# A change to a kernel

A Trainium2 kernel in raw Bass. Each change is traced through the code before it is run; then its result is given, and at the end why.

## The inputs

From the reference program:

~~~python
kernel_name = 'mk_metaformer_d1_conv_nhwc256_r4_3808c6'
~~~

The reference program's inputs, by name, type and shape:

~~~text
x: float32 [4, 32, 32, 64]
L0_conv_ln_g: float32 [64]
L0_conv_ln_b: float32 [64]
L0_conv_in_proj_w: float32 [256, 64]
L0_conv_conv_w: float32 [128, 4]
L0_conv_conv_b: float32 [128]
L0_conv_x_proj_w: float32 [36, 128]
L0_conv_dt_proj_w: float32 [128, 4]
L0_conv_dt_proj_b: float32 [128]
L0_conv_A_log: float32 [128, 16]
L0_conv_D: float32 [128]
L0_conv_out_proj_w: float32 [64, 128]
L0_conv_proj_w: float32 [64, 64]
L0_conv_proj_b: float32 [64]
L0_conv_skip_scale: float32 [1]
L0_ffn_gate_w: float32 [64, 8]
L0_ffn_gate_b: float32 [8]
L0_ffn_w1: float32 [8, 64, 256]
L0_ffn_b1: float32 [8, 256]
L0_ffn_w2: float32 [8, 256, 64]
L0_ffn_b2: float32 [8, 64]
~~~

## The kernel

This version passes the check below. Parts that the changes do not touch are left out, as marked.

~~~python
from contextlib import ExitStack
import concourse.bass as bass
from concourse import mybir
ALU = mybir.AluOpType
ACT = mybir.ActivationFunctionType
AX = mybir.AxisListType.X
F32 = mybir.dt.float32
BF16 = mybir.dt.bfloat16
I32 = mybir.dt.int32
P = 128
B, H, W, C = 4, 32, 32, 64
L = H * W
T = L // P
DI = 2 * C
N = 16
R = 4
TAPS = 4
HALF = 512
E, F = 8, 256
CAP = (B * L * 5 // 4 + E - 1) // E
ET = CAP // P
LN_C_EPS, LN_EPS = 1e-6, 1e-5
HX = C + E
CHUNKS = [(e, k0, k1) for e in range(E) for k0, k1 in ((0, 3), (3, ET))]
BLOCKS = 2 * E
BAR = 2.0 ** 100
R_RES, R_PRB, R_ID, ROW = C, 2 * C, 2 * C + 1, 2 * C + 2
LT = 2
LW = LT * P
UNITS = [(b, 0, T) for b in range(B - 1)] + [(B - 1, 0, T - LT), (B - 1, T - LT, LT)]
V = len(UNITS)
LAST, CARRY = V - 1, V - 2
NOWHERE = 1 << 20
CSLOTS = 4
class Chain:
    def __init__(self, eng, sem, turn, steps):
        self.eng, self.sem, self.base, self.steps, self.n = eng, sem, turn * steps, steps, 0
    def __call__(self, ins):
        self.n += 1
        assert self.n <= self.steps
        ins.then_inc(self.sem, 1)
        self.eng.wait_ge(self.sem, self.base + self.n)
    def end(self):
        assert self.n == self.steps, (self.n, self.steps)
def metaformer_layer(nc, x, ln_g, ln_b, in_proj_w, conv_w, conv_b, x_proj_w, dt_proj_w, dt_proj_b, A_log,
# ... lines 46 to 49 left out
    slots_dram = nc.dram_tensor("slots", (E * CAP, ROW), F32, kind="Internal").ap()
    bc_rows = nc.dram_tensor("bc_rows", (B, 2 * N, L), F32, kind="Internal").ap()
    with ExitStack() as ctx:
        def sb(name, shape, dt=F32):
            return ctx.enter_context(nc.sbuf_tensor(name, shape, dt))
        def sem(name):
            return ctx.enter_context(nc.semaphore(name))
        Bp = ctx.enter_context(nc.psum_tensor("Bp", [P, L], F32))
        Cp = ctx.enter_context(nc.psum_tensor("Cp", [P, L], F32))
        Yp = ctx.enter_context(nc.psum_tensor("Yp", [P, L], F32))
        M0 = ctx.enter_context(nc.psum_tensor("M0", [P, HALF], F32))
        M1 = ctx.enter_context(nc.psum_tensor("M1", [P, HALF], F32))
# ... lines 62 to 93 left out
        ggw = sb("ggw", [C, E])
# ... lines 95 to 108 left out
        PW = sb("PW", [C + 1, C])
# ... lines 110 to 129 left out
        bs = sb("bs", [P, 25, T])
        y2 = sb("y2", [P, T, C])
        sq = sb("sq", [P, T, C])
# ... lines 133 to 135 left out
        bT = sb("bT", [C + 1, L])
# ... lines 137 to 140 left out
        earlier = sb("earlier", [P, E, T], BF16)
# ... lines 142 to 145 left out
        def within(buf, start, *dims):
            size = 1
            for d in dims:
                size *= d
            flat = buf[:, :, :].rearrange("p a l -> p (a l)")[:, start:start + size]
            names = "abcd"[:len(dims)]
            if len(dims) == 1:
                return flat
            return flat.rearrange(f"p ({' '.join(names)}) -> p {' '.join(names)}",
                                  **{k: d for k, d in zip(names[1:], dims[1:])})
# ... lines 156 to 171 left out
        def four(buf):
            return buf.rearrange("p (n l) -> p n l", n=4)
# ... lines 174 to 187 left out
            sem, "dt_tr dt_ev dt_mm dt_ready g_half g_rel g_raw".split())
        n_sum, n_xm, n_sq, n_var, n_rstd, n_root, n_z = map(sem, "n_sum n_xm n_sq n_var n_rstd n_root n_z".split())
        (f_tr, f_top, f_mx, f_xcr, f_mz, f_zr, f_silu, f_gate, f_bc, f_row, f_dt, f_am, f_abs, f_exp, f_one, f_ln, f_sq, f_less, f_high, f_pick, f_delta, f_dus, f_du) = map(sem, (
             "f_tr f_top f_mx f_xcr f_mz f_zr f_silu f_gate f_bc f_row "
             "f_dt f_am f_abs f_exp f_one f_ln f_sq f_less f_high f_pick f_delta f_dus f_du").split())
        s_mul, s_dA, s_scan, s_pP, s_sum, s_hl = map(sem, "s_mul s_dA s_scan s_pP s_sum s_hl".split())
        (b_yg, b_op, b_sq, b_y2, b_var, b_rs, b_n2, b_tr, b_n2T, b_pr, b_t1, b_tr3, b_h3T, b_lg, b_cg, b_var3, b_rs3,
         b_lgt, b_h3, b_ld, b_ex, b_oh, b_base, b_acc, b_pos, b_prb, b_ids, b_idx, b_dve, b_dve2, b_dve3, b_res,
         b_sent) = map(sem, (
             "b_yg b_op b_sq b_y2 b_var b_rs b_n2 b_tr b_n2T b_pr b_t1 b_tr3 b_h3T b_lg b_cg b_var3 b_rs3 "
             "b_lgt b_h3 b_ld b_ex b_oh b_base b_acc b_pos b_prb b_ids b_idx b_dve b_dve2 b_dve3 b_res b_sent").split())
        fill_done, w1_zero, bars = sem("fill_done"), sem("w1_zero"), sem("bars")
        b_hx, d_tr, d_xT, d_up, d_hid, d_dn, d_dve, d_diff, d_fin, d_out = map(
            sem, "b_hx d_tr d_xT d_up d_hid d_dn d_dve d_diff d_fin d_out".split())
        e_in = [sem(f"e_in{e}") for e in range(E)]
        e_out = [sem(f"e_out{i}") for i in range(2)]
        e_zero, e_tr, e_xT, e_up, e_h0, e_h1, e_dn, e_y, e_yo, e_dve, e_diff = map(sem, (
            "e_zero e_tr e_xT e_up e_h0 e_h1 e_dn e_y e_yo e_dve e_diff").split())
        def at(buf, b):
            return buf[:, b % 2, :]
        def at_half(buf, b, q):
            return buf[:, b % 2, q * HALF:(q + 1) * HALF]
        def at_tiles(buf, b):
            return buf[:, bass.ds(b, 1), :, :].rearrange("p b t c -> p (b t) c")
        def over(col, n):
            return col.unsqueeze(2).broadcast_to([P, col.shape[1], n])
        def last(v):
            return v == LAST
        def mixer_bank(v):
            return Cp[:, 0:HALF] if last(v) else M0[:, :]
        def turn_bank(v, q):
            if last(v):
                return Yp[:, 0:HALF]
            return (M1, M0 if v == CARRY else M1)[q][:, :]
        def ring(q):
            return (N * LAST - 3 + q) % 3
        def span(v):
            return slice(UNITS[v][1] * P, (UNITS[v][1] + UNITS[v][2]) * P)
        HB = [slice(0, HALF), slice(HALF, L)]
        def whole(v):
            return UNITS[v][2] > T // 2
        def pieces(v):
            c = span(v)
            return [slice(max(c.start, h.start), min(c.stop, h.stop)) for h in HB if max(c.start, h.start) < min(c.stop, h.stop)]
        def quad(v, q):
            return max(0, min(4, UNITS[v][2] - 4 * q))
        def quads(v):
            return sum((UNITS[i][2] + 3) // 4 for i in range(v))
        def sent(v):
            return 16 + 16 * sum(UNITS[i][2] for i in range(v))
        def rows(v):
            return rows_[:, v % 2]
        def work(i, nt):
            return M0[:, i * T * E:i * T * E + nt * E].rearrange("p (t e) -> p t e", e=E)
        def column(i, nt):
            return M0[:, 6 * T * E + i * T:6 * T * E + i * T + nt]
        def tiles(psum, n, k=T):
            return psum.rearrange("p (t c) -> p t c", t=k)[:, :, 0:n]
        def bank(f, stage, q):
            if stage == "norm":
                return (M0, M1)[q][:, :]
            return (M1 if (stage, q) == ("conv", 0) else M0)[:, :]
        block = ctx.enter_context(nc.Block())
        @block.sync
        def _(sp):
            sp.dma_start(xs_in[:, 0], x_dram[0]).then_inc(x_first, 16)
            for dst, src in ((wi[:, :, :], in_proj_w.rearrange("(h p) c -> p h c", p=P)), (cw[:, :], conv_w)):
                sp.dma_start(dst, src).then_inc(w_first, 16)
            for dst, src in ((gcol[:, :], ln_g.unsqueeze(1)), (bcol[:, :], ln_b.unsqueeze(1)),
                             (cb[:, :], conv_b.unsqueeze(1))):
                sp.dma_start(dst, src).then_inc(w_cols, 16)
            for dst, src in ((dtw[:, :], dt_proj_w), (xdt[:, :], x_proj_w[0:R, :]),
                             (xbc[:, :], x_proj_w[R:R + 2 * N, :]), (dtb[:, :], dt_proj_b.unsqueeze(1))):
                sp.dma_start(dst, src).then_inc(w_dt, 16)
            sp.dma_start(xs_in[:, 1:B], x_dram[1:B].rearrange("b p t c -> p b t c")).then_inc(x_rest, 16)
            for dst, src in ((alog[:, :], A_log), (Dcol[:, :], D.unsqueeze(1)),
# ... lines 264 to 266 left out
                             (b1r[:, :], b1.rearrange("e (h f) -> (e h) f", h=2))):
                sp.dma_start(dst, src).then_inc(w_in, 16)
            def late():
                for dst, src in ((w1s[0:C, :, :], w1.rearrange("e c f -> c e f")),
                                 (w2s[:, :, :, :], w2.rearrange("e (h f) c -> f e h c", h=2)),
                                 (b2s[:, :, :], b2.unsqueeze(0).broadcast_to([P, E, C])), (b2z[C:HX, :], b2)):
                    sp.dma_start(dst, src).then_inc(late_in, 16)
            def store_rows(s):
                sp.wait_ge(f_row, 2 * s + 2)
                sp.dma_start(bc_rows[s], bcs[0:2 * N, s % 2, :]).then_inc(bc_stored, 16)
            def bring_B(v, n):
                k, b, c = N * v + n, UNITS[v][0], span(v)
                if k >= CSLOTS:
                    sp.wait_ge(s_mul, k - CSLOTS + 1)
                sp.dma_start(bsb[:, k % CSLOTS, c], bc_rows[b, n:n + 1, c].broadcast_to([P, c.stop - c.start])
                             ).then_inc(b_in[k % CSLOTS], 16)
            def bring_C(v, n):
                k, b, c = N * v + n, UNITS[v][0], span(v)
                if k >= CSLOTS:
                    sp.wait_ge(s_pP, k - CSLOTS + 1)
                sp.dma_start(csb[:, k % CSLOTS, c], bc_rows[b, N + n:N + n + 1, c].broadcast_to([P, c.stop - c.start])
                             ).then_inc(c_in[k % CSLOTS], 16)
            def store_residual(v):
                b, t0, nt = UNITS[v]
                sp.wait_ge(b_t1, v + 1)
                sp.dma_start(out_dram[b, :, t0:t0 + nt, :], rows(v)[:, 0:nt, R_RES:R_RES + C]).then_inc(b_res, 16)
            def bring_four(q, which):
                b, c = UNITS[LAST][0], span(LAST)
                dst, sems, r = ((rows_B[q], qb_in, 4 * q), (rows_C[q], qc_in, N + 4 * q))[which]
                sp.dma_start(dst, bc_rows[b, r:r + 4, c].unsqueeze(0).broadcast_to([P, 4, LW])).then_inc(sems[q], 16)
# ... lines 297 to 380 left out
            def scan(v, n):
                k, c = N * v + n, span(v)
                pool.wait_ge(c_in[k % CSLOTS], 16 * (k // CSLOTS + 1))
                pool.wait_ge(s_scan, k + 1)
                if k >= 4:
                    pool.wait_ge(s_sum, k - 3)
                po.tensor_tensor(prod[:, k % 4, c], h[:, k % 3, c], csb[:, k % CSLOTS, c], ALU.mult).then_inc(s_pP, 1)
            def front(f, n):
                if n == 10:
                    pool.wait_ge(f_ln, f + 1)
                    po.tensor_tensor(tabs[:, :], yt_free[:, :], tabs[:, :], ALU.subtract).then_inc(f_less, 1)
                if n == 11:
                    po.tensor_tensor(trel[:, :], trel[:, :], ex[:, :], ALU.add).then_inc(f_high, 1)
                if n == 13:
                    pool.wait_ge(f_pick, f + 1)
                    pool.wait_ge(f_high, f + 1)
                    if f >= 2:
                        pool.wait_ge(s_dA, N * (f - 1))
                    po.tensor_tensor(at(delta, f), trel[:, :], tabs[:, :], ALU.subtract).then_inc(f_delta, 1)
                if n == 14:
                    pool.wait_ge(f_delta, f + 1)
                    po.tensor_tensor(te[:, :], at(delta, f), at(u, f), ALU.mult).then_inc(f_dus, 1)
            def back(v, n):
                b, t0, nt = UNITS[v]
                if n == 13:
                    if v:
                        m = UNITS[v - 1][2]
                        pool.wait_ge(b_pos, v)
                        po.tensor_tensor(earlier[:, :, 0:m], earlier[:, :, 0:m], oh[:, :, 0:m], ALU.add).then_inc(b_acc, 1)
                    if not last(v):
                        if v >= 2:
                            pool.wait_ge(b_sent, sent(v - 1))
                        po.tensor_copy(rows(v)[:, 0:nt, R_ID:R_ID + 1].bitcast(I32),
                                       ids[:, b, t0:t0 + nt].unsqueeze(2)).then_inc(b_ids, 1)
            def scatter(v, t0, t1):
                if t0 == 0:
                    pool.wait_ge(b_sent, sent(v))
                pool.wait_ge(b_idx, v + 1)
                pool.wait_ge(b_h3, v + 1)
                pool.wait_ge(b_prb, v + 1)
                pool.wait_ge(b_ids, v + 1)
                for t in range(t0, t1):
                    po.indirect_dma_start(slots_dram[:, :], bass.IndirectOffsetOnAxis(ap=slot[:, v % 2, t:t + 1], axis=0),
                                          rows(v)[:, t, :], None, bounds_check=last_slot,
                                          oob_is_err=False).then_inc(b_sent, 16)
# ... lines 426 to 439 left out
            def products(p):
                k, w = N * LAST + 2 * p, slice(p % 2 * 2 * LW, (p % 2 + 1) * 2 * LW)
                buf = h[:, ring(p // 2), w]
                pool.wait_ge(qc_in[p // 2], 16)
                pool.wait_ge(s_scan, k + 2)
                po.tensor_tensor(buf, buf, rows_C[p // 2].rearrange("p n l -> p (n l)")[:, w], ALU.mult).then_inc(s_pP, 2)
# ... lines 446 to 466 left out
        def _(act):
            ac = nc.scalar
            def act_set():
                ac.preload_act_table_set("natural_log_exp_and_others")
            def front(f, n):
# ... lines 472 to 517 left out
                if n in (11, 12):
                    q = n - 11
                    act.wait_ge(f_mz, 2 * f + q + 1)
                    if f >= 2:
                        act.wait_ge(b_yg, f - 1)
                    ac.activation(at_half(sz, f, q), M0[:, :], ACT.Copy).then_inc(f_zr, 1)
                if n == 12 and f == B - 1:
                    act.drain()
# ... lines 526 to 531 left out
            def decay(v, n):
                k, c = N * v + n, span(v)
                if k >= 3:
                    act.wait_ge(s_scan, k - 2)
                ac.activation(dA[:, k % 3, c], at(delta, UNITS[v][0])[:, c], ACT.Exp, scale=aneg[:, n:n + 1]).then_inc(s_dA, 1)
            def decay_last(n):
                q = n // 4
                if q < 3:
                    act.wait_ge(s_scan, N * LAST - 2 + q)
                else:
                    act.wait_ge(s_scan, N * LAST + 4)
                ac.activation(dA[:, ring(q), n % 4 * LW:(n % 4 + 1) * LW], at(delta, B - 1)[:, span(LAST)], ACT.Exp,
                              scale=aneg[:, n:n + 1]).then_inc(s_dA, 1)
            def carry(n):
                k = N * CARRY + n
                act.wait_ge(s_scan, k + 1)
                ac.activation(hl[:, n:n + 1], h[:, k % 3, span(CARRY).stop - 1:span(CARRY).stop], ACT.Copy).then_inc(s_hl, 1)
            def inverse_root(o, nt):
                ac.activation(bs[:, o + 1, 0:nt], bs[:, o, 0:nt], ACT.Ln, scale=1.0 / C, bias=eps5[:, 0:1])
                act.drain()
                return ac.activation(bs[:, o + 2, 0:nt], bs[:, o + 1, 0:nt], ACT.Exp, scale=-0.5)
            def back(v, n):
                nt = UNITS[v][2]
                if n == 2:
                    act.wait_ge(b_op, v + 1)
                    ac.activation(sq[:, 0:nt, :], tiles(mixer_bank(v)[:, 0:nt * C], C, nt), ACT.Square).then_inc(b_sq, 1)
                    if v < CARRY:
                        ac.activation(y2[:, 0:nt, :], tiles(M0[:, 0:nt * C], C, nt), ACT.Copy).then_inc(b_y2, 1)
                if n == 3:
                    act.wait_ge(b_var, v + 1)
                    inverse_root(0, nt).then_inc(b_rs, 1)
                    if v < CARRY:
                        act.drain()
                        for t in range(nt):
                            ins = ac.activation(n2[:, t, 0:C], y2[:, t, :], ACT.Copy, scale=bs[:, 2, t:t + 1])
                        ins.then_inc(b_n2, 1)
                if n in (5, 6) and quad(v, n - 5):
                    q, w = n - 5, quad(v, n - 5) * P
                    act.wait_ge(b_tr, quads(v) + q + 1)
                    ac.activation(bT[:, q * HALF:q * HALF + w], turn_bank(v, q)[0:C + 1, 0:w], ACT.Copy).then_inc(b_n2T, 1)
                if n in (8, 9) and quad(v, n - 8):
                    q, w = n - 8, quad(v, n - 8) * P
                    act.wait_ge(b_tr3, quads(v) + q + 1)
                    ac.activation(bT[0:C, q * HALF:q * HALF + w], turn_bank(v, q)[0:C, 0:w], ACT.Copy).then_inc(b_h3T, 1)
                if n in (10, 11) and quad(v, n - 10):
                    q, m = n - 10, quad(v, n - 10)
                    act.wait_ge(b_lg, quads(v) + q + 1)
                    src = tiles(turn_bank(v, q)[:, 0:m * C], C, m)
                    ac.activation(sq[:, 4 * q:4 * q + m, :], src, ACT.Square)
                    ac.activation(cg[:, 4 * q:4 * q + m, :], src, ACT.Copy).then_inc(b_cg, 1)
                if n == 13:
                    act.wait_ge(b_var3, v + 1)
                    inverse_root(10, nt).then_inc(b_rs3, 1)
                if n == 14:
                    act.wait_ge(b_ld, v + 1)
                    ac.activation(lex[:, 0:nt, :], ld[:, 0:nt, :], ACT.Exp).then_inc(b_ex, 1)
                if n == 15 and not last(v):
                    act.wait_ge(b_oh, v + 1)
                    ac.activation(bs[:, 23, 0:nt], bs[:, 21, 0:nt], ACT.Copy, scale=-float(CAP),
                                  bias=float(E * CAP)).then_inc(b_base, 1)
                if n == (15 if v == CARRY else 13) and not last(v):
                    act.drain()
                    if v >= 2:
                        act.wait_ge(b_sent, sent(v - 1))
                    for t in range(nt):
                        ins = ac.activation(rows(v)[:, t, 0:C], cg[:, t, :], ACT.Copy, scale=bs[:, 12, t:t + 1])
                    ins.then_inc(b_h3, 1)
            act_set()
            act.wait_ge(n_xm, 1)
            ac.activation(squares[:, 0:T, :], fz[:, 0], ACT.Square).then_inc(n_sq, 1)
            act.wait_ge(n_var, 1)
            act.wait_ge(pool_init, 3)
# ... lines 604 to 631 left out
            ins.then_inc(f_ln, 1)
            ac.activation(te[:, :], ex[:, :], ACT.Square, scale=0.5 ** 0.5).then_inc(f_sq, 1)
            for q in range(2):
                act.wait_ge(f_mz, q + 1)
# ... lines 636 to 639 left out
            ac.activation(pwT[:, :], M0[0:C, 0:C], ACT.Copy)
            ac.activation(b1c[:, :], M0[:, C:C + 2 * E], ACT.Copy).then_inc(w_ev, 1)
            act.drain()
            ac.activation(aneg[:, :], aneg[:, :], ACT.Copy, scale=-1.0)
            act.drain()
            def other_roots():
                act.wait_ge(w_mm, 1)
                ac.activation(woT[:, :], M0[:, 128:192], ACT.Copy)
                ac.activation(ggw[:, :], M0[0:C, 192:192 + E], ACT.Copy)
                ac.activation(PW[:, :], M0[0:C + 1, 256:256 + C], ACT.Copy).then_inc(w_ready, 1)
                act.wait_ge(n_var, 2)
                ac.activation(fs[:, 3, T:B * T], fs[:, 2, T:B * T], ACT.Ln, scale=(1.0 + LN_EPS) / C, bias=in_eps[:, :])
                act.drain()
                ac.activation(fs[:, 5, T:B * T], fs[:, 3, T:B * T], ACT.Exp, scale=-0.5).then_inc(n_root, 1)
            for v in range(LAST):
# ... lines 655 to 658 left out
                    other_roots()
                for n in range(16):
                    if n + 2 < 16:
                        decay(v, n + 2)
                    if v == CARRY and n:
                        carry(n - 1)
                    if v and n < 8:
                        back(v - 1, n)
                    if v + 1 < B:
                        front(v + 1, n)
                    if v and n >= 8:
                        back(v - 1, n)
            for n in range(8):
                decay_last(n)
            carry(N - 1)
            for n in range(8, 12):
                decay_last(n)
            back(CARRY, 2)
            back(CARRY, 3)
            for n in range(12, N):
                decay_last(n)
            for n in (5, 6, 8, 9, 10, 11, 13, 14, 15):
                back(CARRY, n)
            def channels(i):
                e, k0, k1 = CHUNKS[i]
                act.wait_ge(e_tr, i + 1)
                if e >= 2:
                    act.wait_ge(e_up, 2 * (i - 3))
                ac.activation(xT[0:C, e % 2, k0 * P:k1 * P], Bp[0:C, 0:(k1 - k0) * P], ACT.Copy).then_inc(e_xT, 1)
            def hidden(i):
                e, k0, k1 = CHUNKS[i]
                c, w = slice(k0 * P, k1 * P), (k1 - k0) * P
                act.wait_ge(e_up, 2 * i + 1)
                if e >= 2:
                    act.wait_ge(e_dn, e - 1)
                ac.activation(h0[:, e % 2, c], Cp[:, 0:w], ACT.Relu, bias=b1c[:, 2 * e:2 * e + 1]).then_inc(e_h0, 1)
                act.wait_ge(e_up, 2 * i + 2)
                ac.activation(h1[:, e % 2, c], Cp[:, HALF:HALF + w], ACT.Relu,
                              bias=b1c[:, 2 * e + 1:2 * e + 2]).then_inc(e_h1, 1)
            def dense_hidden(j):
                act.wait_ge(d_up, j + 1)
                if j >= 2:
                    act.wait_ge(d_dn, j - 1)
                ac.activation(hid[:, j % 2, :], Yp[:, j % 2 * HALF:j % 2 * HALF + LW], ACT.Relu,
                              bias=b1c[:, j:j + 1]).then_inc(d_hid, 1)
            for n in (2, 3, 5, 8, 10, 13, 14):
                back(LAST, n)
            channels(0)
            for i in range(len(CHUNKS)):
                if i + 1 < len(CHUNKS):
                    channels(i + 1)
                hidden(i)
# ... lines 711 to 718 left out
        def _(pe):
            te_ = nc.tensor
            idn = ident[:, :]
            def idle(m):
                for _ in range(m):
                    te_.matmul(Bp[:, 0:HALF], idn, ident[:, :].unsqueeze(1).broadcast_to([P, 4, P]), start=True, stop=True)
            def front(f, n):
                if n == 0:
                    pe.wait_ge(n_z, 2)
                    pe.wait_ge(f_row, 2 * f)
                    if f >= 2:
                        pe.wait_ge(f_zr, 2 * f - 2)
                    if f >= 3:
                        pe.wait_ge(b_idx, f - 2)
                    for q in range(2):
                        for t in range(4):
                            ins = te_.transpose(bank(f, "norm", q)[0:C, t * P:(t + 1) * P], fz[:, f, 4 * q + t, :],
                                                idn)
                        ins.then_inc(f_tr, 1)
                if n in (2, 3):
                    q = n - 2
                    pe.wait_ge(f_top, 2 * f + q + 1)
                    if q == 1 and f >= 2:
                        pe.wait_ge(b_y2, f - 1)
                    dst = bank(f, "conv", q)
                    te_.matmul(dst, tapA[:, :], xnT[:, f % 3, q * HALF:(q + 1) * HALF], start=True, stop=False)
                    te_.matmul(dst, tapB[:, :], xnT[:, f % 3, 2 + q * HALF:2 + (q + 1) * HALF], start=False,
                               stop=True).then_inc(f_mx, 1)
                if n in (5, 6):
                    q = n - 5
                    if q == 0:
                        pe.wait_ge(f_silu, f + 1)
                    else:
                        pe.wait_ge(f_row, 2 * f + 1)
                    te_.matmul(bank(f, "rows", q), bcT[:, :, :].rearrange("p k r -> p (k r)"), at_half(u, f, q),
                               start=True, stop=True).then_inc(f_bc, 1)
                if n in (6, 7):
                    q = n - 6
                    if q == 0:
                        pe.wait_ge(f_row, 2 * f + 2)
                    else:
                        pe.wait_ge(f_am, 2 * f - 1)
                    te_.matmul(bank(f, "step", q), wdt[:, :], at_half(u, f, q), start=True, stop=True).then_inc(f_dt, 1)
                if n in (10, 11):
                    q = n - 10
                    if q == 0:
                        pe.wait_ge(f_am, 2 * f)
                    else:
                        pe.wait_ge(f_zr, 2 * f - 1)
                    te_.matmul(bank(f, "gate", q), wzT[:, :], xnT[0:C, f % 3, 3 + q * HALF:3 + (q + 1) * HALF], start=True,
                               stop=True).then_inc(f_mz, 1)
            def add_state(v, n):
                k, b = N * v + n, UNITS[v][0]
                if n == 0:
                    pe.wait_ge(b_yg, v)
                    pe.wait_ge(f_silu, b + 1)
                    for c in pieces(v):
                        te_.matmul(Yp[:, c], diagD[:, :], u[:, b % 2, c], start=True, stop=False,
                                   skip_group_check=True)
                pe.wait_ge(s_pP, k + 1)
                for c in pieces(v):
                    ins = te_.matmul(Yp[:, c], idn, prod[:, k % 4, c], start=False, stop=(n == 15),
                                     skip_group_check=True)
                ins.then_inc(s_sum, 1)
            def back(v, n):
                b, t0, nt = UNITS[v]
                if n == 1:
# ... lines 786 to 789 left out
                    for t in range(nt):
                        tok = 3 + (t0 + t) * P
                        te_.matmul(mixer_bank(v)[:, t * C:(t + 1) * C], xnT[0:C, b % 3, tok:tok + P], sk[:, :], start=(t == 0),
                                   stop=False, skip_group_check=True)
                    pe.wait_ge(b_yg, v + 1)
                    for t in range(nt):
                        tok = (t0 + t) * P
                        ins = te_.matmul(mixer_bank(v)[:, t * C:(t + 1) * C], yt[:, tok:tok + P], woT[:, :], start=False,
                                         stop=(t == nt - 1), skip_group_check=True)
                    ins.then_inc(b_op, 1)
                if n in (4, 5) and quad(v, n - 4):
                    q = n - 4
                    if q == 0:
                        pe.wait_ge(b_n2, v + 1)
                    elif v < CARRY:
                        pe.wait_ge(b_n2T, quads(v) + 1)
                    for t in range(quad(v, q)):
                        ins = te_.transpose(turn_bank(v, q)[0:C + 1, t * P:(t + 1) * P], n2[:, 4 * q + t, :], idn)
                    ins.then_inc(b_tr, 1)
                if n == 6:
                    if v < CARRY:
                        pe.wait_ge(b_n2T, quads(v + 1))
                    for t in range(nt):
                        if v >= CARRY and t % 4 == 0:
                            pe.wait_ge(b_n2T, quads(v) + t // 4 + 1)
                        ins = te_.matmul(turn_bank(v, 0)[:, t * C:(t + 1) * C], bT[:, t * P:(t + 1) * P], PW[:, :], start=True, stop=True)
                    ins.then_inc(b_pr, 1)
                if n in (8, 9) and quad(v, n - 8):
                    q = n - 8
                    if q == 0:
                        pe.wait_ge(b_t1, v + 1)
                    elif v < CARRY:
                        pe.wait_ge(b_h3T, quads(v) + 1)
                    for t in range(quad(v, q)):
                        ins = te_.transpose(turn_bank(v, q)[0:C, t * P:(t + 1) * P], rows(v)[:, 4 * q + t, R_RES:R_RES + C], idn)
                    ins.then_inc(b_tr3, 1)
                if n in (10, 11) and quad(v, n - 10):
                    q = n - 10
                    pe.wait_ge(b_h3T, quads(v + 1) if v < CARRY else quads(v) + q + 1)
                    if q == 1 and v < CARRY:
                        pe.wait_ge(b_cg, quads(v) + 1)
                    for t in range(quad(v, q)):
                        ins = te_.matmul(turn_bank(v, q)[:, t * C:(t + 1) * C], bT[0:C, (4 * q + t) * P:(4 * q + t + 1) * P],
                                         cen[:, :], start=True, stop=True)
                    ins.then_inc(b_lg, 1)
                if n == 12:
                    if v + 2 < B:
                        pe.wait_ge(f_zr, 2 * (v + 2))
                    if v == CARRY:
                        pe.wait_ge(b_cg, quads(v + 1))
                    if last(v):
                        pe.wait_ge(b_idx, v)
                    for t in range(nt):
                        ins = te_.matmul(M0[:, t * E:(t + 1) * E], bT[0:C, t * P:(t + 1) * P], ggw[:, :], start=True,
                                         stop=True)
                    ins.then_inc(b_lgt, 1)
                if n == 15:
                    pe.wait_ge(b_oh, v + 1)
                    rank = M1[:, T * E:2 * T * E].rearrange("p (e t) -> p e t", e=E)
                    te_.matmul(rank[:, :, 0:nt], tri[:, :], oh[:, :, 0:nt], start=True, stop=False, skip_group_check=True)
# ... lines 850 to 896 left out
            te_.transpose(M0[0:C, 0:C], pw[:, :], ident[0:C, 0:C])
            te_.transpose(M0[:, C:C + 2 * E], b1r[:, :], ident[0:2 * E, 0:2 * E]).then_inc(w_tr, 1)
            pe.wait_ge(w_fold, 1)
            pe.wait_ge(w_ev, 1)
            te_.matmul(M0[:, 128:192], wo[:, :], cen[:, :], start=True, stop=True)
            te_.matmul(M0[0:C, 192:192 + E], cen[:, :], gw[:, :], start=True, stop=True)
            te_.matmul(M0[0:C + 1, 256:256 + C], gfold[:, :], pwT[:, :], start=True, stop=False)
            te_.matmul(M0[0:C + 1, 256:256 + C], last1[:, :], pb[:, :], start=False, stop=True).then_inc(w_mm, 1)
            pe.wait_ge(w_ready, 1)
            for v in range(LAST):
                for n in range(16):
                    if v + 1 < B:
                        front(v + 1, n)
                        if n == 1:
                            pe.wait_ge(f_top, 2 * v + 4)
                        if n == 4:
                            pe.wait_ge(f_xcr, 2 * v + 1)
                    if n == 0 and v:
                        add_state(v - 1, 15)
                    if v:
                        back(v - 1, n)
                    if n:
                        add_state(v, n - 1)
            def turn(i):
                e, k0, k1 = CHUNKS[i]
                pe.wait_ge(e_in[e], 16)
                if i:
                    pe.wait_ge(e_xT, i)
                else:
                    pe.wait_ge(s_scan, N * V)
                for k in range(k0, k1):
                    ins = te_.transpose(Bp[0:C, (k - k0) * P:(k - k0 + 1) * P], xe[e][:, k, 0:C], idn)
                ins.then_inc(e_tr, 1)
            def up(i):
                e, k0, k1 = CHUNKS[i]
                pe.wait_ge(e_xT, i + 1)
                for k in range(2):
                    if i:
                        pe.wait_ge((e_h0, e_h1)[k], i)
                    else:
                        pe.wait_ge(s_mul, N * V)
                    te_.matmul(Cp[:, k * HALF:k * HALF + (k1 - k0) * P], w1s[:, e, k * P:(k + 1) * P],
                               xT[:, e % 2, k0 * P:k1 * P], start=True, stop=True).then_inc(e_up, 1)
            def down(e):
                pe.wait_ge(e_h0, 2 * e + 2)
                pe.wait_ge(e_h1, 2 * e + 2)
                if e:
                    pe.wait_ge(e_y, e)
                for k in range(ET):
                    for i, part in enumerate((h0, h1)):
                        ins = te_.matmul(Bp[:, HALF + k * C:HALF + (k + 1) * C], part[:, e % 2, k * P:(k + 1) * P],
                                         w2s[:, e, i, :], start=(i == 0), stop=(i == 1))
                ins.then_inc(e_dn, 1)
            def dense_turn():
                pe.wait_ge(b_hx, 1)
                pe.wait_ge(b_yg, V)
                for t in range(LT):
                    ins = te_.transpose(Yp[0:HX, HALF + t * P:HALF + (t + 1) * P], hx[:, t, :], idn)
                ins.then_inc(d_tr, 1)
            def dense_up(j):
                e, part = j // 2, j % 2
                if j < 2:
                    pe.wait_ge(d_xT, 1)
                else:
                    pe.wait_ge(d_hid, j - 1)
                te_.matmul(Yp[:, j % 2 * HALF:j % 2 * HALF + LW], w1s[0:HX, e, part * P:(part + 1) * P], hxT[0:HX, :], start=True,
                           stop=True).then_inc(d_up, 1)
            def dense_down(j):
                e, part = j // 2, j % 2
                if j == 0:
                    pe.wait_ge(b_idx, V)
                    for t in range(LT):
                        te_.matmul(M0[:, t * C:(t + 1) * C], hxT[0:HX, t * P:(t + 1) * P], b2z[0:HX, :], start=(t == 0),
                                   stop=False, skip_group_check=True)
                pe.wait_ge(d_hid, j + 1)
                for t in range(LT):
                    ins = te_.matmul(M0[:, t * C:(t + 1) * C], hid[:, j % 2, t * P:(t + 1) * P], w2s[:, e, part, :],
                                     start=False, stop=(j == BLOCKS - 1 and t == LT - 1), skip_group_check=True)
                ins.then_inc(d_dn, 1)
            def add_pair(p):
                k, c = N * LAST + 2 * p, span(LAST)
                if p == 0:
                    pe.wait_ge(b_yg, LAST)
                    te_.matmul(Yp[:, c], diagD[:, :], u[:, UNITS[LAST][0] % 2, c], start=True, stop=False,
                               skip_group_check=True)
                pe.wait_ge(s_pP, k + 2)
                for i in range(2):
                    ins = te_.matmul(Yp[:, c], idn, h[:, ring(p // 2), (p % 2 * 2 + i) * LW:(p % 2 * 2 + i + 1) * LW],
                                     start=False, stop=(p == 7 and i == 1), skip_group_check=True)
                ins.then_inc(s_sum, 2)
# ... lines 987 to 1031 left out
        def _(dve):
            ve = nc.vector
            X = mybir.AxisListType.X
            def front(f, n):
                if n == 12:
                    dve.wait_ge(f_less, f + 1)
                    dve.wait_ge(f_sq, f + 1)
                    ve.copy_predicated(tabs[:, :], small[:, :], te[:, :]).then_inc(f_pick, 1)
            def drive(v, n):
                k = N * v + n
                if k:
                    dve.wait_ge(s_scan, k)
                dve.wait_ge(b_in[k % CSLOTS], 16 * (k // CSLOTS + 1))
                ve.tensor_tensor(Bp[:, span(v)], Cp[:, span(v)], bsb[:, k % CSLOTS, span(v)], ALU.mult).then_inc(s_mul, 1)
            def drive_four(q):
                k, c = N * LAST + 4 * q, span(LAST)
                dve.wait_ge(s_scan, k)
                dve.wait_ge(qb_in[q], 16)
                ve.tensor_tensor(four(Bp[:, :]), Cp[:, c].unsqueeze(1).broadcast_to([P, 4, LW]), rows_B[q],
                                 ALU.mult).then_inc(s_mul, 4)
            def scan_last(n):
                k, q, w = N * LAST + n, n // 4, slice(n % 4 * LW, (n % 4 + 1) * LW)
                if n % 4 == 0:
                    if q < 3:
                        dve.wait_ge(s_pP, N * LAST - 2 + q)
                    else:
                        dve.wait_ge(s_sum, N * LAST + 4)
                    dve.wait_ge(s_mul, k + 4)
                dve.wait_ge(s_hl, max(n + 1, N - 2 + min(q, 2)))
                dve.wait_ge(s_dA, k + 1)
                ve.tensor_tensor_scan(h[:, ring(q), w], dA[:, ring(q), w], Bp[:, w], hl[:, n:n + 1], ALU.mult,
                                      ALU.add).then_inc(s_scan, 1)
            def scan(v, n):
                k, c = N * v + n, span(v)
                if k >= 3:
                    dve.wait_ge(s_pP, k - 2)
                if N * CARRY <= k - 3 < N * (CARRY + 1):
                    dve.wait_ge(s_hl, k - 3 - N * CARRY + 1)
                dve.wait_ge(s_mul, k + 1)
                dve.wait_ge(s_dA, k + 1)
                ve.tensor_tensor_scan(h[:, k % 3, c], dA[:, k % 3, c], Bp[:, c], 0.0, ALU.mult, ALU.add).then_inc(s_scan, 1)
                if n + 1 < 16:
                    drive(v, n + 1)
            def back(v, n):
                b, t0, nt = UNITS[v]
                c = span(v)
                if n == 0:
                    dve.wait_ge(s_sum, 16 * v + 16)
                    dve.wait_ge(f_gate, b + 1)
                    ve.tensor_tensor(yt[:, c], Yp[:, c], sz[:, b % 2, c], ALU.mult).then_inc(b_yg, 1)
                if n == 2:
                    dve.wait_ge(b_sq, v + 1)
                    ve.reduce_sum(bs[:, 0, 0:nt], sq[:, 0:nt, :], X).then_inc(b_var, 1)
                if n == 3 and v >= CARRY:
                    dve.wait_ge(b_rs, v + 1)
                    ve.tensor_tensor(n2[:, 0:nt, 0:C], tiles(mixer_bank(v)[:, 0:nt * C], C, nt), over(bs[:, 2, 0:nt], C),
                                     ALU.mult).then_inc(b_n2, 1)
                if n == 7:
                    dve.wait_ge(b_pr, v + 1)
                    if v >= 2:
                        dve.wait_ge(b_sent, sent(v - 1))
                        dve.wait_ge(b_res, 16 * (v - 1))
                    ve.tensor_tensor(rows(v)[:, 0:nt, R_RES:R_RES + C], tiles(turn_bank(v, 0)[:, 0:nt * C], C, nt),
                                     xs_in[:, b, t0:t0 + nt, :], ALU.add).then_inc(b_t1, 1)
                if n == 12:
                    dve.wait_ge(b_cg, quads(v + 1))
                    ve.reduce_sum(bs[:, 10, 0:nt], sq[:, 0:nt, :], X).then_inc(b_var3, 1)
                if n == 13:
                    link = Chain(dve, b_dve, v, 3)
                    dve.wait_ge(b_lgt, v + 1)
                    dve.wait_ge(b_rs3, v + 1)
                    link(ve.tensor_tensor(work(1, nt), work(0, nt), over(bs[:, 12, 0:nt], E), ALU.mult))
                    link(ve.tensor_tensor(work(2, nt), work(1, nt), gb[:, :].unsqueeze(1).broadcast_to([P, nt, E]), ALU.add))
                    link(ve.tensor_reduce(bs[:, 20, 0:nt], work(2, nt), X, ALU.max))
                    link.end()
                    ve.tensor_tensor(work(3, nt), work(2, nt), over(bs[:, 20, 0:nt], E), ALU.is_equal)
                    ve.tensor_tensor(ld[:, 0:nt, :], work(2, nt), over(bs[:, 20, 0:nt], E), ALU.subtract).then_inc(b_ld, 1)
                if n == 14:
                    link = Chain(dve, b_dve2, v, 2)
# ... lines 1111 to 1116 left out
                    ve.tensor_tensor(oh[:, :, 0:nt].rearrange("p e t -> p t e"), work(4, nt),
                                     over(bs[:, 21, 0:nt], E), ALU.is_equal).then_inc(b_oh, 1)
                    if last(v):
                        ve.tensor_tensor(hx[:, :, C:HX], work(4, nt), over(bs[:, 21, 0:nt], E), ALU.is_equal)
                        ve.tensor_tensor(hx[:, :, 0:C], cg[:, 0:nt, :], over(bs[:, 12, 0:nt], C),
                                         ALU.mult).then_inc(b_hx, 1)
                if n == 15:
                    link = Chain(dve, b_dve3, v, 5)
# ... lines 1125 to 1128 left out
                    else:
                        ve.reciprocal(rows(v)[:, 0:nt, R_PRB:R_PRB + 1], bs[:, 22, 0:nt].unsqueeze(2)).then_inc(b_prb, 1)
                    dve.wait_ge(b_pos, v + 1)
                    link(ve.tensor_tensor(work(5, nt), M1[:, T * E:2 * T * E].rearrange("p (e t) -> p t e", e=E)[:, 0:nt],
                                          oh[:, :, 0:nt].rearrange("p e t -> p t e"), ALU.mult))
                    link(ve.reduce_sum(column(0, nt), work(5, nt), X))
                    if last(v):
                        link(ve.tensor_scalar(bs[:, 24, 0:nt], column(0, nt), float(CAP), None, ALU.is_lt))
                        ve.tensor_tensor(bs[:, 23, 0:nt], bs[:, 24, 0:nt], bs[:, 19, 0:nt], ALU.mult).then_inc(b_idx, 1)
                        return
                    link(ve.tensor_scalar(bs[:, 24, 0:nt], column(0, nt), float(CAP), float(2 * E * CAP), ALU.is_ge, ALU.mult))
                    dve.wait_ge(b_base, v + 1)
                    link(ve.tensor_tensor(column(1, nt), column(0, nt), bs[:, 23, 0:nt], ALU.add))
                    link.end()
                    ve.tensor_tensor(slot[:, v % 2, 0:nt], column(1, nt), bs[:, 24, 0:nt], ALU.add).then_inc(b_idx, 1)
            ve.memset(w1s[C:P, :, :], 0.0).then_inc(w1_zero, 1)
            ve.memset(b2z[0:C, :], 0.0)
            x0, z0 = xs_in[:, 0], fz[:, 0]
            xr, zr = (buf[:, 1:B].rearrange("p b t c -> p (b t) c") for buf in (xs_in, fz))
            dve.wait_ge(x_first, 16)
            ve.reduce_sum(fs[:, 0, 0:T], x0, X).then_inc(n_sum, 1)
            dve.wait_ge(n_sum, 1)
            ve.scalar_tensor_tensor(z0, over(fs[:, 0, 0:T], C), -1.0 / C, x0, ALU.mult, ALU.add).then_inc(n_xm, 1)
            dve.wait_ge(n_sq, 1)
            ve.reduce_sum(fs[:, 2, 0:T], squares[:, 0:T, :], X).then_inc(n_var, 1)
            dve.wait_ge(n_rstd, 1)
            ve.tensor_tensor(z0, z0, over(fs[:, 5, 0:T], C), ALU.mult).then_inc(n_z, 1)
            dve.wait_ge(w_cols, 16 * 3)
            for q in range(2):
# ... lines 1158 to 1269 left out
_INS = ['x', 'L0_conv_ln_g', 'L0_conv_ln_b', 'L0_conv_in_proj_w', 'L0_conv_conv_w', 'L0_conv_conv_b',
# ... lines 1271 to 1273 left out
_OUTS = [((4, 32, 32, 64), 'float32')]
def kernel(**inputs):
# ... lines 1276 to 1281 left out
    for name in _INS:
        a = _np.ascontiguousarray(inputs[name])
        arrays[f"in_{name}_dram"] = a
        args.append(nc.dram_tensor(f"in_{name}_dram", a.shape, _mybir.dt.from_np(a.dtype), kind="ExternalInput").ap())
    for i, (shape, dtype) in enumerate(_OUTS):
        dt = _mybir.dt.from_np(_np.dtype(dtype))
        args.append(nc.dram_tensor(f"out_{i}_dram", shape, dt, kind="ExternalOutput").ap())
# ... lines 1289 to 1293 left out
~~~

## The check

Each version is built for the chip and then run in the instruction-level simulator with its race detector on. The run must end, and the outputs must be finite and agree with the reference within bounds. A version can fail by a data race, a semaphore race, a deadlock, NaN or inf, wrong values, a read of memory that it has not written, or a refusal by the build. The simulator fills memory that was never written with NaN and refuses most reads of bytes that still belong to an earlier tile.

## Change 1, to the kernel above

~~~diff
--- before.py
+++ after.py
@@ -191,10 +191,10 @@
              "f_tr f_top f_mx f_xcr f_mz f_zr f_silu f_gate f_bc f_row "
              "f_dt f_am f_abs f_exp f_one f_ln f_sq f_less f_high f_pick f_delta f_dus f_du").split())
         s_mul, s_dA, s_scan, s_pP, s_sum, s_hl = map(sem, "s_mul s_dA s_scan s_pP s_sum s_hl".split())
-        (b_yg, b_op, b_sq, b_y2, b_var, b_rs, b_n2, b_tr, b_n2T, b_pr, b_t1, b_tr3, b_h3T, b_lg, b_cg, b_var3, b_rs3,
+        (b_yg, b_op, b_sq, b_y2, b_rs, b_n2, b_tr, b_n2T, b_pr, b_t1, b_tr3, b_h3T, b_lg, b_cg, b_rs3,
          b_lgt, b_h3, b_ld, b_ex, b_oh, b_base, b_acc, b_pos, b_prb, b_ids, b_idx, b_dve, b_dve2, b_dve3, b_res,
          b_sent) = map(sem, (
-             "b_yg b_op b_sq b_y2 b_var b_rs b_n2 b_tr b_n2T b_pr b_t1 b_tr3 b_h3T b_lg b_cg b_var3 b_rs3 "
+             "b_yg b_op b_sq b_y2 b_rs b_n2 b_tr b_n2T b_pr b_t1 b_tr3 b_h3T b_lg b_cg b_rs3 "
              "b_lgt b_h3 b_ld b_ex b_oh b_base b_acc b_pos b_prb b_ids b_idx b_dve b_dve2 b_dve3 b_res b_sent").split())
         fill_done, w1_zero, bars = sem("fill_done"), sem("w1_zero"), sem("bars")
         b_hx, d_tr, d_xT, d_up, d_hid, d_dn, d_dve, d_diff, d_fin, d_out = map(
@@ -219,8 +219,18 @@
             if last(v):
                 return Yp[:, 0:HALF]
             return (M1, M0 if v == CARRY else M1)[q][:, :]
+        def products_bank(v, q, m):
+            if v < CARRY:
+                return M1[:, 4 * q * C:(4 * q + m) * C]
+            return turn_bank(v, q)[:, 0:m * C]
         def ring(q):
             return (N * LAST - 3 + q) % 3
+        def parts(v, n, first):
+            if v < CARRY:
+                return (0, 1) if n == first else ()
+            return (n - first,) if n in (first, first + 1) and quad(v, n - first) else ()
+        def logits(v, nt):
+            return (M1 if v < CARRY else M0)[:, 0:nt * E]
         def span(v):
             return slice(UNITS[v][1] * P, (UNITS[v][1] + UNITS[v][2]) * P)
         HB = [slice(0, HALF), slice(HALF, L)]
@@ -554,33 +564,36 @@
                 nt = UNITS[v][2]
                 if n == 2:
                     act.wait_ge(b_op, v + 1)
-                    ac.activation(sq[:, 0:nt, :], tiles(mixer_bank(v)[:, 0:nt * C], C, nt), ACT.Square).then_inc(b_sq, 1)
+                    for t in range(nt):
+                        ins = ac.activation(sq[:, t, :], mixer_bank(v)[:, t * C:(t + 1) * C], ACT.Square, accum_out=bs[:, 0, t:t + 1])
+                    ins.then_inc(b_sq, 1)
                     if v < CARRY:
                         ac.activation(y2[:, 0:nt, :], tiles(M0[:, 0:nt * C], C, nt), ACT.Copy).then_inc(b_y2, 1)
                 if n == 3:
-                    act.wait_ge(b_var, v + 1)
+                    act.wait_ge(b_sq, v + 1)
                     inverse_root(0, nt).then_inc(b_rs, 1)
                     if v < CARRY:
                         act.drain()
                         for t in range(nt):
                             ins = ac.activation(n2[:, t, 0:C], y2[:, t, :], ACT.Copy, scale=bs[:, 2, t:t + 1])
                         ins.then_inc(b_n2, 1)
-                if n in (5, 6) and quad(v, n - 5):
-                    q, w = n - 5, quad(v, n - 5) * P
+                for q in parts(v, n, 5):
+                    w = quad(v, q) * P
                     act.wait_ge(b_tr, quads(v) + q + 1)
                     ac.activation(bT[:, q * HALF:q * HALF + w], turn_bank(v, q)[0:C + 1, 0:w], ACT.Copy).then_inc(b_n2T, 1)
                 if n in (8, 9) and quad(v, n - 8):
                     q, w = n - 8, quad(v, n - 8) * P
                     act.wait_ge(b_tr3, quads(v) + q + 1)
                     ac.activation(bT[0:C, q * HALF:q * HALF + w], turn_bank(v, q)[0:C, 0:w], ACT.Copy).then_inc(b_h3T, 1)
-                if n in (10, 11) and quad(v, n - 10):
-                    q, m = n - 10, quad(v, n - 10)
-                    act.wait_ge(b_lg, quads(v) + q + 1)
-                    src = tiles(turn_bank(v, q)[:, 0:m * C], C, m)
-                    ac.activation(sq[:, 4 * q:4 * q + m, :], src, ACT.Square)
+                for q in parts(v, n, 10):
+                    m = quad(v, q)
+                    act.wait_ge(b_lg, quads(v + 1) if v < CARRY else quads(v) + q + 1)
+                    src = tiles(products_bank(v, q, m), C, m)
+                    for t in range(m):
+                        ac.activation(sq[:, 4 * q + t, :], src[:, t, :], ACT.Square, accum_out=bs[:, 10, 4 * q + t:4 * q + t + 1])
                     ac.activation(cg[:, 4 * q:4 * q + m, :], src, ACT.Copy).then_inc(b_cg, 1)
-                if n == 13:
-                    act.wait_ge(b_var3, v + 1)
+                if n == 12:
+                    act.wait_ge(b_cg, quads(v + 1))
                     inverse_root(10, nt).then_inc(b_rs3, 1)
                 if n == 14:
                     act.wait_ge(b_ld, v + 1)
@@ -662,11 +675,11 @@
                         decay(v, n + 2)
                     if v == CARRY and n:
                         carry(n - 1)
-                    if v and n < 8:
+                    if v and n != 8 and n < 10:
                         back(v - 1, n)
                     if v + 1 < B:
                         front(v + 1, n)
-                    if v and n >= 8:
+                    if v and (n == 8 or n >= 10):
                         back(v - 1, n)
             for n in range(8):
                 decay_last(n)
@@ -677,7 +690,7 @@
             back(CARRY, 3)
             for n in range(12, N):
                 decay_last(n)
-            for n in (5, 6, 8, 9, 10, 11, 13, 14, 15):
+            for n in (5, 6, 8, 9, 10, 11, 12, 14, 15):
                 back(CARRY, n)
             def channels(i):
                 e, k0, k1 = CHUNKS[i]
@@ -701,7 +714,7 @@
                     act.wait_ge(d_dn, j - 1)
                 ac.activation(hid[:, j % 2, :], Yp[:, j % 2 * HALF:j % 2 * HALF + LW], ACT.Relu,
                               bias=b1c[:, j:j + 1]).then_inc(d_hid, 1)
-            for n in (2, 3, 5, 8, 10, 13, 14):
+            for n in (2, 3, 5, 8, 10, 12, 14):
                 back(LAST, n)
             channels(0)
             for i in range(len(CHUNKS)):
@@ -823,24 +836,20 @@
                     for t in range(quad(v, q)):
                         ins = te_.transpose(turn_bank(v, q)[0:C, t * P:(t + 1) * P], rows(v)[:, 4 * q + t, R_RES:R_RES + C], idn)
                     ins.then_inc(b_tr3, 1)
-                if n in (10, 11) and quad(v, n - 10):
-                    q = n - 10
+                for q in parts(v, n, 10):
                     pe.wait_ge(b_h3T, quads(v + 1) if v < CARRY else quads(v) + q + 1)
-                    if q == 1 and v < CARRY:
-                        pe.wait_ge(b_cg, quads(v) + 1)
                     for t in range(quad(v, q)):
-                        ins = te_.matmul(turn_bank(v, q)[:, t * C:(t + 1) * C], bT[0:C, (4 * q + t) * P:(4 * q + t + 1) * P],
+                        ins = te_.matmul(products_bank(v, q, quad(v, q))[:, t * C:(t + 1) * C],
+                                         bT[0:C, (4 * q + t) * P:(4 * q + t + 1) * P],
                                          cen[:, :], start=True, stop=True)
                     ins.then_inc(b_lg, 1)
                 if n == 12:
-                    if v + 2 < B:
-                        pe.wait_ge(f_zr, 2 * (v + 2))
-                    if v == CARRY:
+                    if v <= CARRY:
                         pe.wait_ge(b_cg, quads(v + 1))
                     if last(v):
                         pe.wait_ge(b_idx, v)
                     for t in range(nt):
-                        ins = te_.matmul(M0[:, t * E:(t + 1) * E], bT[0:C, t * P:(t + 1) * P], ggw[:, :], start=True,
+                        ins = te_.matmul(logits(v, nt)[:, t * E:(t + 1) * E], bT[0:C, t * P:(t + 1) * P], ggw[:, :], start=True,
                                          stop=True)
                     ins.then_inc(b_lgt, 1)
                 if n == 15:
@@ -905,6 +914,10 @@
             pe.wait_ge(w_ready, 1)
             for v in range(LAST):
                 for n in range(16):
+                    if n == 5:
+                        if v:
+                            back(v - 1, n)
+                        add_state(v, n - 1)
                     if v + 1 < B:
                         front(v + 1, n)
                         if n == 1:
@@ -913,6 +926,8 @@
                             pe.wait_ge(f_xcr, 2 * v + 1)
                     if n == 0 and v:
                         add_state(v - 1, 15)
+                    if n == 5:
+                        continue
                     if v:
                         back(v - 1, n)
                     if n:
@@ -1079,9 +1094,6 @@
                     dve.wait_ge(s_sum, 16 * v + 16)
                     dve.wait_ge(f_gate, b + 1)
                     ve.tensor_tensor(yt[:, c], Yp[:, c], sz[:, b % 2, c], ALU.mult).then_inc(b_yg, 1)
-                if n == 2:
-                    dve.wait_ge(b_sq, v + 1)
-                    ve.reduce_sum(bs[:, 0, 0:nt], sq[:, 0:nt, :], X).then_inc(b_var, 1)
                 if n == 3 and v >= CARRY:
                     dve.wait_ge(b_rs, v + 1)
                     ve.tensor_tensor(n2[:, 0:nt, 0:C], tiles(mixer_bank(v)[:, 0:nt * C], C, nt), over(bs[:, 2, 0:nt], C),
@@ -1093,14 +1105,14 @@
                         dve.wait_ge(b_res, 16 * (v - 1))
                     ve.tensor_tensor(rows(v)[:, 0:nt, R_RES:R_RES + C], tiles(turn_bank(v, 0)[:, 0:nt * C], C, nt),
                                      xs_in[:, b, t0:t0 + nt, :], ALU.add).then_inc(b_t1, 1)
-                if n == 12:
-                    dve.wait_ge(b_cg, quads(v + 1))
-                    ve.reduce_sum(bs[:, 10, 0:nt], sq[:, 0:nt, :], X).then_inc(b_var3, 1)
                 if n == 13:
                     link = Chain(dve, b_dve, v, 3)
                     dve.wait_ge(b_lgt, v + 1)
                     dve.wait_ge(b_rs3, v + 1)
-                    link(ve.tensor_tensor(work(1, nt), work(0, nt), over(bs[:, 12, 0:nt], E), ALU.mult))
+                    if v + 2 < B:
+                        dve.wait_ge(f_zr, 2 * (v + 2))
+                    link(ve.tensor_tensor(work(1, nt), logits(v, nt).rearrange("p (t e) -> p t e", e=E),
+                                          over(bs[:, 12, 0:nt], E), ALU.mult))
                     link(ve.tensor_tensor(work(2, nt), work(1, nt), gb[:, :].unsqueeze(1).broadcast_to([P, nt, E]), ALU.add))
                     link(ve.tensor_reduce(bs[:, 20, 0:nt], work(2, nt), X, ALU.max))
                     link.end()
~~~

### Trace

1. Hunks in order.
   - b_var and b_var3 leave both name lists.
   - New helpers: products_bank, parts, logits.
   - ACT back: the n==2 squares run per tile with accum_out into bs[:,0]. The n==3 root waits b_sq. Both bT copies move to n==5 for v<CARRY. The n==10 squares use accum_out into bs[:,10], and the third root moves from 13 to 12.
   - ACT loop: back(v-1, 9) now precedes front. The call lists for CARRY and LAST have 12 in place of 13.
   - PE: products for v<CARRY fill M1 at n==10, and logits for v<CARRY go to M1.
   - PE loop: at n==5, back and add_state come before front.
   - DVE: two reduce_sums are removed, a f_zr wait is added, and logits are read through logits().

2. Numbers. UNITS is (0,0,8), (1,0,8), (2,0,8), (3,0,6), (3,6,2), so V=5, LAST=4, CARRY=3. quads(0..5) = 0,2,4,6,8,9. parts(0,5,5)=(0,1) and parts(0,6,5)=(). parts(3,5,5)=(0,) and parts(3,6,5)=(1,), with quads of 4 and 2 tiles. parts(4,10,10)=(0,), and parts(4,11,10) is empty since quad(4,1)=0. b_n2T, b_lg and b_cg keep their totals.

3. Is the accumulator form legal and ordered? The input is [P,64] of PSUM, the output is sq[:,t,:] in SBUF fp32, and accum_out is a [P,1] column of bs. The Trainium skill's ScalarE page gives ACTIVATE an accumulator output that adds along the free dimension. Each t has its own column, so no sum crosses tiles. The last of nt instructions raises b_sq, and `act.wait_ge(b_sq, v + 1)` stands before the Ln. ScalarE is a strict FIFO, and the increment sits on the last producer. At n==10 the squares precede the Copy that raises b_cg, and n==12 waits b_cg to quads(v+1): 2, 4, 6, 8, 9. The Ln's inputs are covered.

4. Which orders did the removed DVE blocks carry? b_var3 placed ACT's write of bs[:,12] after DVE's earlier read of it. DVE reads bs[:,12] of v-1 in the first link of n==13, and b_ld comes after that link's wait. ACT waited `b_ld, v` at n==14 of v-1, before its n==12 of v. For bs[:,2], DVE reads it only for CARRY and LAST. Between those, ACT waits b_tr of CARRY, which PE raises after b_n2. sq now has ACT alone as writer. The DVE wait on b_cg at n==12 also covered cg for hx, and b_rs3 is raised after b_cg on the same ACT queue. All covered.

5. M1 during n==10 for v=0. PE waits `b_h3T` to 2, so both transposes are copied out. It then writes columns 0..255 (q=0) and 256..511 (q=1), with b_lg reaching 1 and then 2. ACT waits b_lg at quads(1)=2 for both q, so its reads cannot meet PE's writes in that bank. The dropped b_cg wait between quads is therefore unnecessary: the halves no longer overlap, being 4*64=256 columns each and 2048 bytes in all, exactly one bank. For v=1 the values are 4, and for v=2 they are 6.

6. Logits in M1. PE at n==12 waits `b_cg, quads(v + 1)` for every v<=CARRY, after which ACT has finished M1. It writes columns 0..63. DVE reads them after b_lgt. The rank matmul goes to columns 64..127 of the same bank with start=True, clearing written bits but not data. It waits b_oh, raised well after DVE's first link. Front's use of M1 (norm q=1, conv q=0) ends by `f_top` at n==1 and `f_xcr` at n==4. In the next loop front waits b_idx f-2, and f=3 needs 1, raised by unit 0. No bank overlap arises. DVE's first link has a single PSUM input (M1), an SBUF scale, and an fp32 PSUM output.

7. Does DVE's work(1) in M0 meet front's gate? PE's f_zr wait is gone. DVE now waits f_zr at 2*(v+2): 4 for v=0, 6 for v=1. PE's `f_zr, 2 * f - 1` for gate q=1 implies that front f ends at 2f, and f=v+2, so both gate halves have been read. For v=2 no front runs in loop 3. The M0 mixer reads of unit 2 precede b_cg on ACT, and b_lgt follows b_cg. For CARRY the q=1 products in M0 are read before b_cg=8, which PE awaits. LAST still waits b_idx and has its products in Yp.

8. Can the n==5 reorder block? In loop v, ACT at n==5 runs decay(v,7), which needs s_scan 16v+5, and then back. It waits b_tr for q=0 (PE n==4), copies, and waits b_tr for q=1. PE's n==5 back waits b_n2T at quads+1 from that first copy and now stands ahead of front(5). So ACT's second wait is met without PE's front(5). PE's add_state(v,3) and (v,4) need products 3 and 4, hence scans 3 and 4, whose decays were issued at ACT n==1 and n==2. Pool's printed front begins at n==10. ACT's front before n==5 and DVE's loop are left out, so whether they need f_bc that early cannot be read. f_bc comes from PE's own n==5, which makes it unlikely. `continue` avoids a doubled back and add_state, and loop 0 calls add_state(0,4) once.

9. Back before front at ACT n==9. It waits b_tr3 for q=1. PE's n==9 has no front work. It needs b_h3T from ACT n==8, and add_state(v,7), hence product 7, which needs scan count 16v+8. ACT's decay(v,11) at n==9 already needs count 16v+9 ahead of front(9), so DVE cannot depend on front(9) there. At n==10 both b_lg increments come before PE's front(11), which waits ACT's front(11). ACT's back(10) does not need that one. No cycle in the printed lines.

10. bT with two early copies: PE's last reads of the previous turn (logits) precede b_tr in PE order. n==8's rewrite follows b_tr3, behind the n==6 products. ACT n==13's h3 reads bs[:,12] after its drain, with the root issued at n==12. CARRY's list has 12 before 15, and LAST's has 12 before 14.

11. Weighing. No fault appears in the printed lines. The riskiest new access is DVE writing work(1) to M0 beside front's gate, closed by `dve.wait_ge(f_zr, 2 * (v + 2))`. Next is M1 holding logits, closed by the b_cg wait. What remains open is the left-out loop order of DVE and ACT's early front. The forecast is a pass.

Verdict before the run: it passes the check (chance of passing: 82 in 100).

### Result

The version passed the check. It also gave the right result on a Trainium2 chip.

## Why change 1 passed

A near version failed with a data race:

~~~text
PsumBankConflict: PSUM bank conflict (core 0): Activation READ(M1) and the earlier PE WRITE(M1) both use PSUM bank 7, partitions 0-31, and nothing orders them: the earlier instruction is PE instruction #171 and engine Activation is only synchronized with PE instructions through #167.
Prior Instruction I-2052 :  PE Matmult out=[dt.float32@M1_set+448:[[512, 128], [1, 64]]] in=[dt.float32@cen_set:[[64, 64], [1, 64]], dt.float32@bT_set+896:[[1024, 64], [1, 128]]] start_tensor_calc=True stop_tensor_calc=True tile_size=(64, 128) tile_position=(0, 0)  update:S[b_lg]++1
[cut]
~~~

From that version to this one:

~~~diff
--- before.py
+++ after.py
@@ -586,10 +586,7 @@
                     act.wait_ge(b_tr3, quads(v) + q + 1)
                     ac.activation(bT[0:C, q * HALF:q * HALF + w], turn_bank(v, q)[0:C, 0:w], ACT.Copy).then_inc(b_h3T, 1)
-                for q in (0, 1):
-                    if n != (10 if v < CARRY else 10 + q) or not quad(v, q):
-                        continue
+                for q in parts(v, n, 10):
                     m = quad(v, q)
-                    if q == 0 or v >= CARRY:
-                        act.wait_ge(b_lg, quads(v) + q + 1)
+                    act.wait_ge(b_lg, quads(v + 1) if v < CARRY else quads(v) + q + 1)
                     src = tiles(products_bank(v, q, m), C, m)
                     for t in range(m):
@@ -843,6 +840,5 @@
                     pe.wait_ge(b_h3T, quads(v + 1) if v < CARRY else quads(v) + q + 1)
                     for t in range(quad(v, q)):
-                        ins = te_.matmul(products_bank(v, q, 4)[:, t * C:(t + 1) * C] if v < CARRY else
-                                         turn_bank(v, q)[:, t * C:(t + 1) * C],
+                        ins = te_.matmul(products_bank(v, q, quad(v, q))[:, t * C:(t + 1) * C],
                                          bT[0:C, (4 * q + t) * P:(4 * q + t + 1) * P],
                                          cen[:, :], start=True, stop=True)
~~~

For v<CARRY both product halves sit in bank M1, as they did before the change, but now at separate columns. PE writes columns 0..255 and then 256..511 with no wait on ACT's reads between them, because the old `pe.wait_ge(b_cg, quads(v) + 1)` is gone. ACT's read of the first half can therefore meet PE's write of the second half in the same bank. Separate columns do not help: the Trainium skill's PSUM page says engines must be kept apart by bank and quadrant, not by address.

The closing line is `act.wait_ge(b_lg, quads(v + 1) if v < CARRY else quads(v) + q + 1)`. For v=0 it waits for 2, which is both halves.

The near version waited only when `q == 0 or v >= CARRY`, and only for `quads(v) + q + 1`, which is 1 for v=0 and covers the first half alone. Its message fits. The PE write is at `M1_set+448` with `bT_set+896`, which is tile 7, the last of q=1. ACT was synchronized through PE #167 and the write is #171, four PE instructions later, matching the four tiles of q=1. Which ACT read met it is cut off; likely a Square or Copy of M1, of either half, since the second half's reads had no wait of their own.

The kernel before the change was protected by a separate b_lg wait at 10 and 11 and by PE's b_cg wait before q=1.

The trace in hindsight. The forecast was right. Step 5 decided it: ACT waits b_lg at quads(1)=2 for both halves, so its reads of M1 start only after PE's eighth product, and removing the b_cg wait is safe. The near run confirms that this wait is the one that matters. Steps 8 and 9 rested partly on the left-out DVE loop and ACT front; the pass settles that the reordering at n==5 and n==9 does not deadlock in this build.

To carry over. When two product groups that took turns in one PSUM bank, with a wait between them, are written to it back to back, check that the reader's semaphore value covers the last write to the whole bank, not only the columns it reads.
